# A change to a kernel

A Trainium2 kernel in raw Bass. Each change is traced through the code before it is run; then its result is given, and at the end why.

## The inputs

From the reference program:

~~~python
kernel_name = 'mk_adaln_ffn_d1_seqx_r4_9cc64b'
~~~

The reference program's inputs, by name, type and shape:

~~~text
x: float32 [64, 64, 512]
itok_B_0_7: int32 [64]
fside_8xS_0: float32 [8, 64]
L0_cond_weights: float32 [8, 64, 64]
L0_ffn_router_w: float32 [512, 8]
L0_ffn_router_b: float32 [8]
L0_ffn_expert_w: float32 [8, 512, 512]
L0_ffn_expert_b: float32 [8, 512]
L0_ffn_proj_w: float32 [512, 512]
L0_ffn_proj_b: float32 [512]
L0_ffn_norm_w: float32 [512]
~~~

## The kernel

This version passes the check below. Parts that the changes do not touch are left out, as marked.

~~~python
from contextlib import ExitStack
import concourse.bass as bass
from concourse import mybir
F32 = mybir.dt.float32
F32R = mybir.dt.float32r
F16 = mybir.dt.float16
BF16 = mybir.dt.bfloat16
I32 = mybir.dt.int32
U32 = mybir.dt.uint32
ALU = mybir.AluOpType
ACT = mybir.ActivationFunctionType
AX = mybir.AxisListType
P = 128
TOP_K = 2
RING = 4
LOG_P = 7
EPS = 1e-6
def run_tiles(eng, n, body, lead=1):
    for t in range(lead * RING):
        body(t, t % RING, t // RING)
    turns = (n - 1) // RING
    with eng.Fori(lead, turns) as turn:
        for s in range(RING):
            body(turn * RING + s, s, turn)
    for t in range(turns * RING, n):
        body(t, t % RING, turns)
def held_values(nc, eng, table, first, n, most):
    return nc.values_load_multi_w_load_instructions(table[0:1, bass.ds(first, n)], engines=[eng.engine],
                                                    min_val=0, max_val=most,
                                                    skip_runtime_bounds_check_because="the table is clamped on the chip")[1]
def from_tile(t, k):
    return not isinstance(t, int) or t >= k
def adaln_moe_ffn(nc, x, subject, side, cond_w, router_w, router_b, expert_w, expert_b, proj_w, proj_b, norm_w, out):
    B, C, T = x.shape
    E, _, D = cond_w.shape
    assert B * D % P == 0 and 2 * C == P and 2 * D == P and side.shape == (E, D)
    NT = B * D // P
    KC = T // P
    assert KC == RING and E == NT // RING == 8 and T == 512
    AHEAD = RING - 1
    SLOT_TILES = TOP_K * NT + E - 1
    LOCAL = NT
    NC = E * LOCAL
    assert SLOT_TILES % RING == RING - 1
    SHIFT_LOCAL = LOCAL.bit_length() - 1
    W_EXPERT = KC * T
    SHIFT_W, SHIFT_B = W_EXPERT.bit_length() - 1, T.bit_length() - 1
    MID = NT * P // 2
# ... lines 49 to 51 left out
    z_dram = nc.dram_tensor("z_rows", [NT * P, T], F32).ap()
    y_dram = nc.dram_tensor("expert_rows", [SLOT_TILES * P, T], F32).ap()
    base = (nc.sbuf_base + 63) // 64 * 64
    top = [base]
    def sb(name, shape, dt, at=None):
        size = 1
        for n in shape[1:]:
            size *= n
        size *= {F32: 4, F32R: 4, I32: 4, U32: 4, F16: 2, BF16: 2}[dt]
        size = (size + 31) // 32 * 32
        where = top[0] if at is None else at[0]
        if at is None:
            top[0] += size
        else:
            at[0] += size
        return nc.alloc_sbuf_tensor_at(name, shape, dt, offset=where).ap()
    w_at = top[0]
    w_hi = sb("w_hi", [P, E * W_EXPERT], F32R)
    w_lo = sb("w_lo", [P, E * W_EXPERT], F32R)
    eb_at = [top[0]]
    eb_all = sb("eb_all", [P, E * T], F32)
    x_hi = sb("x_hi", [P, RING, T], F32R, eb_at)
    x_lo = sb("x_lo", [P, RING, T], F32R, eb_at)
    rows = sb("rows", [P, 14, T], F32)
    X_RAW, Z_ROW, Z_T, W_RAW, Z_SLOT, Y_SLOT = 0, 4, 8, 10, 0, 4
    part_hi = sb("part_hi", [P, 2, T], F32R)
    part_lo = sb("part_lo", [P, 2, T], F32R)
    early_at = top[0]
    early = [early_at]
    cw_raw = sb("cw_raw", [P, E, D], F32, early)
    cw_parts = sb("cw_parts", [P, E, 2, D], F32R, early)
    bd = sb("bd", [P, RING, 2, P], F32R, early)
    oh_slot = sb("oh_slot", [P, RING * TOP_K, P], F16, early)
    oh_combo = sb("oh_combo", [P, RING * TOP_K, NC], F16, early)
    early_end = early[0]
    late = [early_at]
    p_hi = sb("p_hi", [P, KC * T], F32R, late)
    p_lo = sb("p_lo", [P, KC * T], F32R, late)
    top[0] = max(early_end, late[0])
    over = [w_at]
    ya = sb("ya", [P, RING, T], F32, over)
# ... lines 93 to 103 left out
    nw_all = sb("nw_all", [P, T], F32, over)
    ident = sb("ident", [P, P], F32)
    tri = sb("tri", [P, P], BF16)
    ones = sb("ones", [P, P], BF16)
    iota_combo = sb("iota_combo", [P, NC], F16)
    zeros_16 = sb("zeros_16", [P, P], F16)
    iota_e = sb("iota_e", [P, E], F32)
    iota_t = sb("iota_t", [P, SLOT_TILES], F32)
    token = sb("token", [P, NT], F32)
    subj = sb("subj", [P, B], I32)
    subj_f = sb("subj_f", [P, B], F32)
    side_t = sb("side_t", [P, E], F32)
    bias_sel = sb("bias_sel", [P, NT, E], F32)
    bias = sb("bias", [P, NT], F32)
    rw = sb("rw", [P, KC, E], F32)
    rb = sb("rb", [P, E], F32)
    lg = sb("lg", [P, RING, E], F32)
    v8 = sb("v8", [P, RING, 8], F32)
    i8 = sb("i8", [P, RING, 8], U32)
    idx_f = sb("idx_f", [P, RING, TOP_K], F32)
    oh_all = sb("oh_all", [P, NT, TOP_K, E], BF16)
    chosen = sb("chosen", [P, 1 + RING, E], BF16)
    chosen_sum = sb("chosen_sum", [P, E], F32)
    rank_sel = sb("rank_sel", [P, RING, TOP_K, E], F32)
    rank_all = sb("rank_all", [P, NT, TOP_K], F32)
    rank_i = sb("rank_i", [P, RING, TOP_K], I32)
    slot_i = sb("slot_i", [P, RING, TOP_K], I32)
    local_i = sb("local_i", [P, RING, TOP_K], I32)
    slot_f = sb("slot_f", [P, RING, TOP_K], F32)
# ... lines 133 to 137 left out
    cnt_i = sb("cnt_i", [P, E], I32)
# ... lines 139 to 148 left out
    b_off = sb("b_off", [1, 1 + SLOT_TILES], I32)
    base_sel = rows[:, Z_T, :].rearrange("p (t k e) -> p t k e", k=TOP_K, e=E)
    base_row = sb("base_row", [P, NT, TOP_K], F32)
    slot_row = sb("slot_row", [P, NT, TOP_K], I32)
    idx_ring = sb("idx_ring", [P, RING], I32)
    idx2_ring = sb("idx2_ring", [P, RING, TOP_K], I32)
    eps_c = sb("eps_c", [P, 1], F32)
    ssq = sb("ssq", [P, RING], F32)
    rms = sb("rms", [P, RING], F32)
    rinv = sb("rinv", [P, RING], F32)
    assert top[0] <= nc.sbuf_top, (top[0], nc.sbuf_top)
    with ExitStack() as ctx:
        bank = [ctx.enter_context(nc.psum_tensor(f"bank{i}", [P, T], F32)) for i in range(8)]
        ps_z, ps_zt = bank[0:2], bank[2:4]
        ps_logit, ps_rank, ps_table, ps_count = bank[4:8]
        ps_gt, ps_h = bank[0:2], bank[2:4]
        ps_ct, ps_o = bank[4:6], bank[6:8]
        def sem(name):
            return ctx.enter_context(nc.semaphore(name))
        x_loaded = [sem(f"x_loaded{s}") for s in range(RING)]
        w_loaded = [sem(f"w_loaded{s}") for s in range(RING)]
        z_stored = [sem(f"z_stored{s}") for s in range(RING)]
        zg_loaded = [sem(f"zg_loaded{s}") for s in range(RING)]
        y_stored = [sem(f"y_stored{s}") for s in range(RING)]
        ya_loaded = [sem(f"ya_loaded{s}") for s in range(RING)]
        yb_loaded = [sem(f"yb_loaded{s}") for s in range(RING)]
        xz_loaded = [sem(f"xz_loaded{s}") for s in range(RING)]
        o_stored = [sem(f"o_stored{s}") for s in range(RING)]
        subj_loaded, small_loaded, cw_loaded, eb_loaded, pn_loaded = (
            sem(n) for n in ("subj_loaded", "small_loaded", "cw_loaded", "eb_loaded", "pn_loaded"))
        ident_zero, consts_ready, bd_zero, chain0 = (sem(n) for n in ("ident_zero", "consts_ready", "bd_zero", "chain0"))
        cw_hi_done, cw_ready, bias_ready = (sem(n) for n in ("cw_hi_done", "cw_ready", "bias_ready"))
        bd_ready, x_hi_done, x_split = sem("bd_ready"), sem("x_hi_done"), sem("x_split")
        z_mm, z_ready, zt_mm, zt_ready, logit_mm = (sem(n) for n in ("z_mm", "z_ready", "zt_mm", "zt_ready", "logit_mm"))
        w_hi_done, w_lo_done = sem("w_hi_done"), sem("w_lo_done")
        logit_copied, chosen_ready, rank_mm, rank_read = (
            sem(n) for n in ("logit_copied", "chosen_ready", "rank_mm", "rank_read"))
        onehot_ready, table_mm = sem("onehot_ready"), sem("table_mm")
        dve_step = sem("dve_step")
        onehot_step, tail_step = sem("onehot_step"), sem("tail_step")
        sum_ready, count_mm, table_read, tiles_known, rows_known = (
            sem(n) for n in ("sum_ready", "count_mm", "table_read", "tiles_known", "rows_known"))
        gate_exp, gates_ready = sem("gate_exp"), sem("gates_ready")
        p_hi_done, p_lo_done = sem("p_hi_done"), sem("p_lo_done")
        idx_ready, g_tr, g_hi_done, g_split, h_mm, h_read, y_ready = (
            sem(n) for n in ("idx_ready", "g_tr", "g_hi_done", "g_split", "h_mm", "h_read", "y_ready"))
        idx2_ready, ca_done, c_done, c_tr, c_hi_done, c_split, o_mm, pb_step, yv_done, ssq_done, rms_done, rinv_done, n_done, o_done = (
            sem(n) for n in ("idx2_ready", "ca_done", "c_done", "c_tr", "c_hi_done", "c_split", "o_mm", "pb_step",
                             "yv_done", "ssq_done", "rms_done", "rinv_done", "n_done", "o_done"))
        passed_pool, passed_dve = sem("passed_pool"), sem("passed_dve")
        block = ctx.enter_context(nc.Block())
        @block.sync
        def _(sp):
# ... lines 202 to 204 left out
            with nc.allow_non_contiguous_dma("8 x 64 side table, turned on its way in"):
                for half in range(2):
                    sp.dma_start(side_t[half * D:(half + 1) * D, :], side.rearrange("e d -> d e")).then_inc(small_loaded, 16)
            sp.dma_start(rw[:, :, :], router_w.rearrange("(c k) e -> k c e", k=P)).then_inc(small_loaded, 16)
            sp.dma_start(rb[:, :], router_b.partition_broadcast(P)).then_inc(small_loaded, 16)
            W_LAG = 2
            def load_w(t, s):
                if from_tile(t, RING):
                    sp.wait_ge(w_lo_done, t - RING + 1)
                sp.dma_start(rows[:, W_RAW + s, :], w_rows[bass.ds(t * P, P), :]).then_inc(w_loaded[s], 16)
            def routing(t, s, turn):
                if from_tile(t, RING):
                    sp.wait_ge(x_split, t - RING + 1)
                sp.dma_start(rows[:, X_RAW + s, :], x_rows[bass.ds(t * P, P), :]).then_inc(x_loaded[s], 16)
                if from_tile(t, W_LAG):
                    load_w(t - W_LAG, (s - W_LAG) % RING)
# ... lines 221 to 223 left out
            for s in range(RING):
                sp.wait_ge(w_lo_done, NT - RING + s + 1)
                sp.dma_start(rows[:, W_RAW + s, :], proj_w[s * P:(s + 1) * P, :]).then_inc(w_loaded[s], 16)
            sp.wait_ge(z_mm, NT)
            sp.dma_start(eb_all[:, :], expert_b.rearrange("e f -> (e f)").partition_broadcast(P)).then_inc(eb_loaded, 16)
            def store_y(t, s, turn):
                sp.wait_ge(y_ready, t + 1)
                sp.dma_start(y_dram[bass.ds(t * P, P), :], rows[:, Y_SLOT + s, :]).then_inc(y_stored[s], 16)
            run_tiles(sp, SLOT_TILES, store_y)
            sp.wait_ge(h_mm, SLOT_TILES)
            sp.dma_start(pb_two[:, :], proj_b.partition_broadcast(2)).then_inc(pn_loaded, 16)
            sp.dma_start(nw_all[:, :], norm_w.partition_broadcast(P)).then_inc(pn_loaded, 16)
            def store_o(t, s):
                sp.wait_ge(o_done, t + 1)
                sp.dma_start(out_rows[bass.ds(t * P, P), :], o_row[:, s, :]).then_inc(o_stored[s], 16)
            def output(t, s, turn):
                if from_tile(t, RING):
                    sp.wait_ge(o_done, t - RING + 1)
                sp.dma_start(z_res[:, s, :], z_dram[bass.ds(t * P, P), :]).then_inc(xz_loaded[s], 16)
                sp.dma_start(x_res[:, s, :], x_rows[bass.ds(t * P, P), :]).then_inc(xz_loaded[s], 16)
                if from_tile(t, RING):
                    store_o(t - RING, s)
            run_tiles(sp, NT, output)
            for t in range(NT - RING, NT):
                store_o(t, t % RING)
            for s in range(RING):
                sp.wait_ge(o_stored[s], 16 * (NT // RING))
        @block.gpsimd
        def _(pool):
            g = nc.gpsimd
            def waited():
                pool.sem_inc(passed_pool, 1)
            g.memset(ident[:, :], 0.0).then_inc(ident_zero, 1)
            g.memset(tri[:, :], 1.0).then_inc(ident_zero, 1)
            g.memset(ones[:, :], 1.0).then_inc(consts_ready, 1)
            g.memset(eps_c[:, :], EPS).then_inc(consts_ready, 1)
            g.memset(zeros[:, :], 0.0).then_inc(consts_ready, 1)
            g.memset(chosen[:, 0, :], 0.0).then_inc(sum_ready, 1)
            g.memset(zeros_16[:, :], 0.0).then_inc(consts_ready, 1)
            g.iota(iota_combo[:, :], [[1, NC]], base=0, channel_multiplier=0,
                   allow_small_or_imprecise_dtypes=True).then_inc(consts_ready, 1)
            g.iota(iota_e[:, :], [[1, E]], base=0, channel_multiplier=0,
                   allow_small_or_imprecise_dtypes=True).then_inc(consts_ready, 1)
            g.iota(iota_t[:, :], [[1, SLOT_TILES]], base=0, channel_multiplier=0,
                   allow_small_or_imprecise_dtypes=True).then_inc(consts_ready, 1)
            g.iota(token[:, :], [[P, NT]], base=-MID, channel_multiplier=1,
                   allow_small_or_imprecise_dtypes=True).then_inc(consts_ready, 1)
            pool.wait_ge(ident_zero, 2)
            g.affine_select(out=ident[:, :], in_=ident[:, :], compare_op=ALU.not_equal, fill=1.0, base=0,
                            pattern=[[-1, P]], channel_multiplier=1).then_inc(consts_ready, 1)
            g.affine_select(out=tri[:, :], in_=tri[:, :], compare_op=ALU.is_gt, fill=0.0, base=0,
                            pattern=[[1, P]], channel_multiplier=-1).then_inc(consts_ready, 1)
            def w_lo_part(t, s, turn):
                pool.wait_ge(w_hi_done, t + 1)
                flat = bass.ds(t * T, T)
                g.tensor_tensor(w_lo[:, flat], rows[:, W_RAW + s, :], w_hi[:, flat].bitcast(F32),
                                ALU.subtract).then_inc(w_lo_done, 1)
# ... lines 281 to 287 left out
            def gather(t, s, turn):
                if s == 0:
                    combos[:] = held_values(nc, pool, combo_i, t, min(RING, SLOT_TILES - t) if isinstance(t, int) else RING, NC - 1)
                if from_tile(t, RING):
                    pool.wait_ge(zg_loaded[s], 16 * turn)
                    pool.wait_ge(g_tr, t - RING + 1)
                    waited()
                g.tensor_copy(idx_ring[:, s:s + 1], token_of[:, bass.ds(combos[s], 1)]).then_inc(idx_ready, 1)
                pool.wait_ge(idx_ready, t + 1)
                waited()
                g.indirect_dma_start(rows[:, Z_SLOT + s, :], None, z_dram[:, :],
                                     bass.IndirectOffsetOnAxis(idx_ring[:, s:s + 1], 0)).then_inc(zg_loaded[s], 16)
# ... lines 300 to 304 left out
            LAG = RING + 1
            def add_x(t, s):
                pool.wait_ge(n_done, t + 1)
                g.tensor_tensor(o_row[:, s, :], o_row[:, s, :], x_res[:, s, :], ALU.add).then_inc(o_done, 1)
            def output(t, s, turn):
                if from_tile(t, RING):
# ... lines 311 to 326 left out
        def _(act):
            a = nc.scalar
            act.wait_ge(cw_loaded, 32)
            a.activation(cw_parts[:, :, 0, :], cw_raw[:, :, :], ACT.Copy).then_inc(cw_hi_done, 1)
            act.wait_ge(bias_ready, 1)
            def x_hi_part(t, s, turn):
                act.wait_ge(x_loaded[s], 16 * (turn + 1))
                if from_tile(t, RING):
                    act.wait_ge(z_mm, t - RING + 1)
                a.activation(x_hi[:, s, :], rows[:, X_RAW + s, :], ACT.Copy).then_inc(x_hi_done, 1)
            def turned(t, s):
                act.wait_ge(zt_mm, t + 1)
                if from_tile(t, 2):
                    act.wait_ge(logit_mm, t - 1)
                a.activation(rows[:, Z_T + s % 2, :], ps_zt[s % 2][:, :], ACT.Copy).then_inc(zt_ready, 1)
            for t in range(AHEAD):
                x_hi_part(t, t, 0)
            def routing(t, s, turn):
                if not isinstance(t, int) or t + AHEAD < NT:
                    x_hi_part(t + AHEAD, (s + AHEAD) % RING, turn + (s + AHEAD) // RING)
                act.wait_ge(z_mm, t + 1)
                if from_tile(t, RING):
                    act.wait_ge(z_stored[s], 16 * turn)
                    act.wait_ge(zt_mm, t - RING + 1)
                a.activation(rows[:, Z_ROW + s, :], ps_z[s % 2][:, :], ACT.Identity,
                             bias=bias[:, bass.ds(t, 1)]).then_inc(z_ready, 1)
                act.wait_ge(w_loaded[s], 16 * (turn + 1))
                a.activation(w_hi[:, bass.ds(t * T, T)], rows[:, W_RAW + s, :], ACT.Copy).then_inc(w_hi_done, 1)
                act.wait_ge(z_ready, t + 1)
                act.dma_start(z_dram[bass.ds(t * P, P), :], rows[:, Z_ROW + s, :]).then_inc(z_stored[s], 16)
                turned(t, s)
            run_tiles(act, NT, routing)
            act.wait_ge(dve_step, NT // RING * 9)
            a.activation(gates[:, :, 1], gap[:, :], ACT.Exp).then_inc(gate_exp, 1)
            act.wait_ge(table_mm, RING * TOP_K + NT * TOP_K)
            act.wait_ge(x_split, NT)
            for s in range(RING):
                act.wait_ge(w_loaded[s], 16 * (NT // RING + 1))
                a.activation(p_hi[:, s * T:(s + 1) * T], rows[:, W_RAW + s, :], ACT.Copy).then_inc(p_hi_done, 1)
            def silu(t, s):
                act.wait_ge(h_read, t + 1)
                a.activation(rows[:, Y_SLOT + s, :], rows[:, Y_SLOT + s, :], ACT.Silu).then_inc(y_ready, 1)
            def expert(t, s, turn):
                act.wait_ge(g_tr, t + 1)
                if from_tile(t, 2):
                    act.wait_ge(h_mm, t - 1)
                a.activation(part_hi[:, s % 2, :], ps_gt[s % 2][:, :], ACT.Copy).then_inc(g_hi_done, 1)
                if from_tile(t, 1):
                    silu(t - 1, (s + 3) % RING)
# ... lines 376 to 379 left out
            def scale_a(t, s, turn):
                act.wait_ge(ya_loaded[s], 16 * (turn + 1))
                if from_tile(t, 2):
                    act.wait_ge(c_tr, t - 1)
                a.activation(comb[:, s % 2, :], ya[:, s, :], ACT.Copy,
                             scale=gates[:, bass.ds(t, 1), 0]).then_inc(ca_done, 1)
            def rms_of(t, s):
                act.wait_ge(yv_done, t + 1)
                a.activation(junk[:, :], yv[:, s % 2, :], ACT.Square, accum_out=ssq[:, s:s + 1]).then_inc(ssq_done, 1)
                act.wait_ge(ssq_done, t + 1)
                a.activation(rms[:, s:s + 1], ssq[:, s:s + 1], ACT.Sqrt, bias=eps_c[:, :], scale=1.0 / T).then_inc(rms_done, 1)
            scale_a(0, 0, 0)
            def output(t, s, turn):
                if not (isinstance(t, int) and t == NT - 1):
                    scale_a(t + 1, (s + 1) % RING, turn + (s + 1) // RING)
                act.wait_ge(c_tr, t + 1)
                if from_tile(t, 2):
                    act.wait_ge(o_mm, t - 1)
                a.activation(part_hi[:, s % 2, :], ps_ct[s % 2][:, :], ACT.Copy).then_inc(c_hi_done, 1)
                if from_tile(t, 1):
                    rms_of(t - 1, (s + 3) % RING)
            run_tiles(act, NT, output)
            rms_of(NT - 1, (NT - 1) % RING)
        @block.vector
        def _(dve):
            v = nc.vector
            def waited():
                dve.sem_inc(passed_dve, 1)
            v.memset(bd[:, :, :, :].bitcast(F32), 0.0).then_inc(bd_zero, 1)
            dve.wait_ge(cw_hi_done, 1)
            v.tensor_tensor(cw_parts[:, :, 1, :], cw_raw[:, :, :], cw_parts[:, :, 0, :].bitcast(F32),
                            ALU.subtract).then_inc(cw_ready, 2)
            dve.wait_ge(subj_loaded, 16)
            v.tensor_scalar(subj[:, :], subj[:, :], 0.0, float(E - 1), ALU.max, ALU.min).then_inc(chain0, 1)
            dve.wait_ge(chain0, 1)
            v.tensor_copy(subj_f[:, :], subj[:, :]).then_inc(chain0, 1)
            dve.wait_ge(chain0, 2)
            dve.wait_ge(consts_ready, 10)
            for half in range(2):
                lane = slice(half * D, (half + 1) * D)
                mine = subj_f.rearrange("p (t h) -> p h t", h=2)[lane, half, :]
                v.tensor_tensor(bias_sel[lane, :, :], mine.unsqueeze(2).to_broadcast([D, NT, E]),
                                iota_e[lane, :].unsqueeze(1).to_broadcast([D, NT, E]), ALU.is_equal).then_inc(chain0, 1)
            dve.wait_ge(chain0, 4)
            dve.wait_ge(small_loaded, 64)
            v.tensor_tensor(bias_sel[:, :, :], bias_sel[:, :, :], side_t[:, :].unsqueeze(1).to_broadcast([P, NT, E]),
                            ALU.mult).then_inc(chain0, 1)
            dve.wait_ge(chain0, 5)
            v.tensor_reduce(bias[:, :], bias_sel[:, :, :], AX.X, ALU.add).then_inc(bias_ready, 1)
            STEPS = 9
            def x_lo_part(t, s):
                dve.wait_ge(x_hi_done, t + 1)
                v.tensor_tensor(x_lo[:, s, :], rows[:, X_RAW + s, :], x_hi[:, s, :].bitcast(F32),
                                ALU.subtract).then_inc(x_split, 1)
            def choose(grp):
                done = grp * STEPS
                dve.wait_ge(logit_mm, (grp + 1) * RING)
                v.tensor_tensor(lg[:, :, :], ps_logit[:, 0:RING * E].rearrange("p (t e) -> p t e", e=E),
                                rb[:, :].unsqueeze(1).to_broadcast([P, RING, E]), ALU.add).then_inc(logit_copied, 1)
                dve.wait_ge(logit_copied, grp + 1)
                waited()
                for j in range(RING):
                    m = v.max(v8[:, j, :], lg[:, j, :])
                m.then_inc(dve_step, 1)
                dve.wait_ge(dve_step, done + 1)
                waited()
                for j in range(RING):
                    m = v.max_index(i8[:, j, :], v8[:, j, :], lg[:, j, :])
                m.then_inc(dve_step, 1)
                v.tensor_tensor(gap[:, bass.ds(grp * RING, RING)], v8[:, :, 1], v8[:, :, 0], ALU.subtract).then_inc(dve_step, 1)
                dve.wait_ge(dve_step, done + 3)
                v.tensor_copy(idx_f[:, :, :], i8[:, :, 0:TOP_K]).then_inc(dve_step, 1)
                dve.wait_ge(dve_step, done + 4)
                v.tensor_tensor(oh_all[:, bass.ds(grp * RING, RING), :, :],
                                idx_f[:, :, :].unsqueeze(3).to_broadcast([P, RING, TOP_K, E]),
                                iota_e[:, :].unsqueeze(1).unsqueeze(1).to_broadcast([P, RING, TOP_K, E]),
                                ALU.is_equal).then_inc(dve_step, 1)
                dve.wait_ge(dve_step, done + 5)
                oh = oh_all[:, bass.ds(grp * RING, RING), :, :]
                v.tensor_tensor(chosen[:, 1:1 + RING, :], oh[:, :, 0, :], oh[:, :, 1, :], ALU.add).then_inc(chosen_ready, 1)
            def place(grp):
                done = grp * STEPS
                dve.wait_ge(rank_mm, grp + 1)
                v.tensor_tensor(rank_sel[:, :, :, :], oh_all[:, bass.ds(grp * RING, RING), :, :],
                                ps_rank[:, 0:RING * E].rearrange("p (t e) -> p t e", e=E).unsqueeze(2).to_broadcast([P, RING, TOP_K, E]),
                                ALU.mult).then_inc(rank_read, 1)
                v.tensor_reduce(chosen_sum[:, :], chosen[:, :, :].rearrange("p t e -> p e t"), AX.X, ALU.add).then_inc(dve_step, 1)
                dve.wait_ge(rank_read, grp + 1)
                v.tensor_reduce(rank_all[:, bass.ds(grp * RING, RING), :], rank_sel[:, :, :, :], AX.X, ALU.add).then_inc(dve_step, 1)
                dve.wait_ge(dve_step, done + 7)
                v.tensor_copy(chosen[:, 0, :], chosen_sum[:, :]).then_inc(sum_ready, 1)
                v.tensor_copy(rank_i[:, :, :], rank_all[:, bass.ds(grp * RING, RING), :]).then_inc(dve_step, 1)
                dve.wait_ge(dve_step, done + 8)
                v.tensor_scalar(slot_i[:, :, :], rank_i[:, :, :], P - 1, None, ALU.bitwise_and)
                m = v.tensor_scalar(local_i[:, :, :], rank_i[:, :, :], LOG_P, None, ALU.arith_shift_right)
                m.then_inc(dve_step, 1)
                dve.wait_ge(dve_step, done + 9)
                v.tensor_copy(slot_f[:, :, :], slot_i[:, :, :]).then_inc(onehot_step, 1)
                v.scalar_tensor_tensor(combo_f[:, :, :], idx_f[:, :, :], float(LOCAL), local_i[:, :, :],
                                       ALU.mult, ALU.add).then_inc(onehot_step, 1)
            def one_hots(grp, first):
                if first == 0:
                    dve.wait_ge(onehot_step, 2 * (grp + 1))
                for n in range(first, first + HALF):
                    j, k = n // TOP_K, n % TOP_K
                    seq = grp * (RING * TOP_K) + n
                    dve.wait_ge(table_mm, seq + 1)
                    v.tensor_scalar(oh_slot[:, n, :], iota_combo[:, 0:P], slot_f[:, j, k:k + 1],
                                    token[:, bass.ds(grp * RING + j, 1)], ALU.is_equal, ALU.mult)
                    v.tensor_scalar(oh_combo[:, n, :], iota_combo[:, :], combo_f[:, j, k:k + 1], None,
                                    ALU.is_equal).then_inc(onehot_ready, 1)
            who = []
            def subject_weights(t, s, mine):
                if from_tile(t, RING):
                    dve.wait_ge(z_mm, t - RING + 1)
                for half in range(2):
                    lane = slice(half * C, (half + 1) * C)
                    weights = cw_parts.rearrange("p e h d -> p e (h d)")[lane, bass.ds(mine[half], 1), :]
                    v.tensor_copy(bd[lane, s, :, half * D:(half + 1) * D],
                                  weights.rearrange("p e (h d) -> p (e h) d", h=2).bitcast(F32)).then_inc(bd_ready, 1)
            dve.wait_ge(cw_ready, 2)
            dve.wait_ge(bd_zero, 1)
            def operands(t, s, subjects):
                subject_weights(t, s, subjects)
                x_lo_part(t, s)
            HALF = RING * TOP_K // 2
            who[:] = held_values(nc, dve, subj, 0, 4, E - 1)
            operands(0, 0, who[0:2])
            operands(1, 1, who[2:4])
            def routing(t, s, turn):
                if s == 0:
                    who[:] = held_values(nc, dve, subj, 2 * t + 4, min(2 * RING, B - 2 * t - 4) if isinstance(t, int) else 2 * RING, E - 1)
                if not isinstance(t, int) or t + 2 < NT:
                    operands(t + 2, (s + 2) % RING, who[2 * s:2 * s + 2])
                if s == 0 and from_tile(t, 2 * RING):
                    one_hots(turn - 2, HALF)
                if from_tile(t, RING):
                    if s == 1:
                        choose(turn - 1)
                    if s == 2:
                        place(turn - 1)
                    if s == 3:
                        one_hots(turn - 1, 0)
            run_tiles(dve, NT, routing, lead=2)
            last = NT // RING - 1
            one_hots(last - 1, HALF)
            choose(last)
            place(last)
            one_hots(last, 0)
            one_hots(last, HALF)
            dve.wait_ge(count_mm, 1)
            n_tail = [0]
            def link(ins):
                n_tail[0] += 1
                ins.then_inc(tail_step, 1)
                dve.wait_ge(tail_step, n_tail[0])
            link(v.memset(b_off[:, :], 0))
            link(v.tensor_scalar(cnt_i[:, :], ps_count[:, 0:E], float(P - 1), None, ALU.add))
            link(v.tensor_scalar(tiles_i[:, :], cnt_i[:, :], LOG_P, None, ALU.arith_shift_right))
            link(v.tensor_copy(tiles_f[:, :], tiles_i[:, :]))
            link(v.tensor_tensor_scan(tiles_incl[:, :], tiles_f[:, :], zeros[:, :], 0.0, ALU.add, ALU.add))
            link(v.tensor_scalar(step_e[:, :], tiles_f[:, :], -1.0, float(LOCAL), ALU.mult, ALU.add))
            shape = [1, SLOT_TILES, E]
            link(v.tensor_tensor(passed[:, :, :], tiles_incl[0:1, :].unsqueeze(1).to_broadcast(shape),
                                 iota_t[0:1, :].unsqueeze(2).to_broadcast(shape), ALU.is_le))
            link(v.tensor_tensor(passed[:, :, :], passed[:, :, :], step_e[0:1, :].unsqueeze(1).to_broadcast(shape), ALU.mult))
            link(v.tensor_reduce(combo_row[:, :], passed[:, :, :], AX.X, ALU.add))
            link(v.tensor_tensor(combo_row[:, :], combo_row[:, :], iota_t[0:1, :], ALU.add))
            link(v.tensor_scalar(combo_i[:, :], combo_row[:, :], float(NC - 1), None, ALU.min))
            link(v.tensor_scalar(w_off[:, :], combo_i[:, :], SHIFT_LOCAL, SHIFT_W, ALU.arith_shift_right, ALU.arith_shift_left))
            v.tensor_scalar(b_off[:, 1:1 + SLOT_TILES], combo_i[:, :], SHIFT_LOCAL, SHIFT_B, ALU.arith_shift_right, ALU.arith_shift_left).then_inc(tiles_known, 1)
            dve.wait_ge(table_mm, RING * TOP_K + NT * TOP_K)
            v.tensor_scalar(token_of[:, :], ps_table[:, 0:NC], float(MID), None, ALU.add).then_inc(table_read, 1)
            link(v.tensor_tensor(tiles_excl[:, :], tiles_incl[:, :], tiles_f[:, :], ALU.subtract))
            dve.wait_ge(logit_mm, NT)
            link(v.tensor_tensor(base_sel, oh_all[:, :, :, :], tiles_excl[:, :].unsqueeze(1).unsqueeze(1).to_broadcast([P, NT, TOP_K, E]), ALU.mult))
            link(v.tensor_reduce(base_row[:, :, :], base_sel, AX.X, ALU.add))
            v.scalar_tensor_tensor(slot_row[:, :, :], base_row[:, :, :], float(P), rank_all[:, :, :], ALU.mult, ALU.add).then_inc(rows_known, 1)
            dve.wait_ge(gate_exp, 1)
            link(v.tensor_scalar(gate_den[:, :], gates[:, :, 1], 1.0, None, ALU.add))
# ... lines 560 to 568 left out
            def h_bias(t, s, turn, which):
                dve.wait_ge(h_mm, t + 1)
                if from_tile(t, RING):
                    dve.wait_ge(y_stored[s], 16 * turn)
                v.tensor_tensor(rows[:, Y_SLOT + s, :], ps_h[s % 2][:, :], eb_all[:, bass.ds(which, T)],
                                ALU.add).then_inc(h_read, 1)
            def expert(t, s, turn):
                if s == 0:
                    offs[:] = held_values(nc, dve, b_off, t, RING, (E - 1) * T)
                dve.wait_ge(g_hi_done, t + 1)
                v.tensor_tensor(part_lo[:, s % 2, :], ps_gt[s % 2][:, :], part_hi[:, s % 2, :].bitcast(F32),
                                ALU.subtract).then_inc(g_split, 1)
                if from_tile(t, 1):
                    h_bias(t - 1, (s + 3) % RING, turn if s else turn - 1, offs[s])
            run_tiles(dve, SLOT_TILES, expert, lead=2)
            h_bias(SLOT_TILES - 1, (SLOT_TILES - 1) % RING, (SLOT_TILES - 1) // RING, offs[SLOT_TILES % RING])
            def add_b(t, s, turn):
                dve.wait_ge(ca_done, t + 1)
                dve.wait_ge(yb_loaded[s], 16 * (turn + 1))
                v.scalar_tensor_tensor(comb[:, s % 2, :], yb[:, s, :], gates[:, bass.ds(t, 1), 1], comb[:, s % 2, :],
                                       ALU.mult, ALU.add).then_inc(c_done, 1)
            def residual(t, s, turn):
                dve.wait_ge(o_mm, t + 1)
                dve.wait_ge(xz_loaded[s], 32 * (turn + 1))
                if from_tile(t, 2):
                    dve.wait_ge(n_done, t - 1)
                v.tensor_tensor(yv[:, s % 2, :], ps_o[s % 2][:, :], z_res[:, s, :], ALU.add).then_inc(yv_done, 1)
            def normalise(t, s, turn):
                dve.wait_ge(rms_done, t + 1)
                v.reciprocal(rinv[:, s:s + 1], rms[:, s:s + 1]).then_inc(rinv_done, 1)
                dve.wait_ge(rinv_done, t + 1)
                if from_tile(t, RING):
                    dve.wait_ge(o_stored[s], 16 * turn)
                v.scalar_tensor_tensor(o_row[:, s, :], yv[:, s % 2, :], rinv[:, s:s + 1], nw_all[:, :],
                                       ALU.mult, ALU.mult).then_inc(n_done, 1)
# ... lines 604 to 609 left out
            dve.wait_ge(pb_step, 4)
            v.tensor_scalar(pb_two[:, :], pb_two[:, :], ident[0:2, 1:2], None, ALU.mult).then_inc(pb_step, 1)
            dve.wait_ge(pb_step, 5)
            v.scalar_tensor_tensor(pb_parts[0:2, :], pb_hi[:, :].bitcast(F32), ident[0:2, 0:1], pb_two[:, :],
                                   ALU.mult, ALU.add).then_inc(pb_step, 1)
            add_b(0, 0, 0)
            def output(t, s, turn):
                if not (isinstance(t, int) and t == NT - 1):
                    add_b(t + 1, (s + 1) % RING, turn + (s + 1) // RING)
                dve.wait_ge(c_hi_done, t + 1)
                v.tensor_tensor(part_lo[:, s % 2, :], ps_ct[s % 2][:, :], part_hi[:, s % 2, :].bitcast(F32),
                                ALU.subtract).then_inc(c_split, 1)
                if from_tile(t, 1):
                    residual(t - 1, (s + 3) % RING, turn if s else turn - 1)
                if from_tile(t, 2):
                    normalise(t - 2, (s + 2) % RING, turn if s >= 2 else turn - 1)
# ... lines 626 to 630 left out
        def _(pe):
            m = nc.tensor
            def products(dst, lhs_hi, lhs_lo, rhs, start=True):
                n = len(rhs)
                for c in range(n):
                    rhs_hi, rhs_lo = rhs[c]
                    m.matmul(dst, lhs_hi[c], rhs_hi, start=(c == 0 and start), stop=False)
                    m.matmul(dst, lhs_hi[c], rhs_lo, start=False, stop=False)
                    last = m.matmul(dst, lhs_lo[c], rhs_hi, start=False, stop=(c == n - 1))
                return last
            def z_product(t, s):
                pe.wait_ge(x_split, t + 1)
                pe.wait_ge(bd_ready, 2 * (t + 1))
                if from_tile(t, 2):
                    pe.wait_ge(z_ready, t - 1)
                products(ps_z[s % 2][:, :], [bd[:, s, 0, :]], [bd[:, s, 1, :]],
                         [(x_hi[:, s, :], x_lo[:, s, :])]).then_inc(z_mm, 1)
            def ranks(grp):
                pe.wait_ge(chosen_ready, grp + 1)
                pe.wait_ge(sum_ready, grp + 1)
                dst = ps_rank[:, 0:RING * E]
                m.matmul(dst, tri[:, :], chosen[:, 1:1 + RING, :].rearrange("p t e -> p (t e)"), start=True, stop=False)
                for j in range(RING):
                    n = RING - j
                    last = m.matmul(ps_rank[:, j * E:RING * E].rearrange("p (t e) -> p t e", e=E), ones[:, :],
                                    chosen[:, j, :].unsqueeze(1).to_broadcast([P, n, E]), start=False, stop=(j == RING - 1))
                last.then_inc(rank_mm, 1)
            def table(grp, first):
                for n in range(first, first + RING * TOP_K // 2):
                    seq = grp * (RING * TOP_K) + n
                    pe.wait_ge(onehot_ready, seq + 1)
                    final = isinstance(grp, int) and grp == NT // RING - 1 and n == RING * TOP_K - 1
                    m.matmul(ps_table[:, 0:NC], oh_slot[:, n, :], oh_combo[:, n, :], start=False, stop=final,
                             skip_group_check=True).then_inc(table_mm, 1)
            pe.wait_ge(consts_ready, 10)
            pe.wait_ge(small_loaded, 64)
            z_product(0, 0)
            m.matmul(ps_table[:, 0:NC], zeros_16[:, :], iota_combo[:, :], start=True, stop=False,
                     skip_group_check=True).then_inc(table_mm, RING * TOP_K)
            def routing(t, s, turn):
                if not (isinstance(t, int) and t == NT - 1):
                    z_product(t + 1, (s + 1) % RING)
                pe.wait_ge(z_ready, t + 1)
                if from_tile(t, 2):
                    pe.wait_ge(zt_ready, t - 1)
                for c in range(KC):
                    tr = m.transpose(ps_zt[s % 2][:, c * P:(c + 1) * P], rows[:, Z_ROW + s, c * P:(c + 1) * P], ident[:, :])
                tr.then_inc(zt_mm, 1)
                if s == 0 and from_tile(t, 2 * RING):
                    table(turn - 2, 0)
                if s == 1 and from_tile(t, 2 * RING):
                    table(turn - 2, RING * TOP_K // 2)
                if s == 2 and from_tile(t, RING):
                    ranks(turn - 1)
                if from_tile(t, 1):
                    logits(t - 1, (s + 3) % RING, turn)
            def logits(t, s, turn):
                pe.wait_ge(zt_ready, t + 1)
                if s == 0 and from_tile(t, RING - 1):
                    pe.wait_ge(logit_copied, turn)
                for c in range(KC):
                    mm = m.matmul(ps_logit[:, s * E:(s + 1) * E], rows[:, Z_T + s % 2, c * P:(c + 1) * P], rw[:, c, :],
                                  start=(c == 0), stop=(c == KC - 1))
                mm.then_inc(logit_mm, 1)
            run_tiles(pe, NT, routing, lead=2)
            logits(NT - 1, (NT - 1) % RING, NT // RING - 1)
            last = NT // RING - 1
            ranks(last)
            pe.wait_ge(sum_ready, last + 2)
            m.matmul(ps_count[:, 0:E], ones[:, :], chosen[:, 0, :], start=True, stop=True).then_inc(count_mm, 1)
            for grp in (last - 1, last):
                for first in (0, RING * TOP_K // 2):
                    table(grp, first)
            pe.wait_ge(w_lo_done, NT)
            pe.wait_ge(tiles_known, 1)
            def turn_rows(t, s, turn):
                pe.wait_ge(zg_loaded[s], 16 * (turn + 1))
                if from_tile(t, 2):
                    pe.wait_ge(g_split, t - 1)
                for c in range(KC):
                    tr = m.transpose(ps_gt[s % 2][:, c * P:(c + 1) * P], rows[:, Z_SLOT + s, c * P:(c + 1) * P], ident[:, :])
                tr.then_inc(g_tr, 1)
            ats = []
            turn_rows(0, 0, 0)
            def expert(t, s, turn):
# ... lines 716 to 720 left out
                at = ats[s]
                pe.wait_ge(g_split, t + 1)
                if from_tile(t, 2):
                    pe.wait_ge(h_read, t - 1)
                cols = [slice(c * P, (c + 1) * P) for c in range(KC)]
                products(ps_h[s % 2][:, :], [part_hi[:, s % 2, c] for c in cols], [part_lo[:, s % 2, c] for c in cols],
                         [(w_hi[:, bass.ds(at + c * T, T)], w_lo[:, bass.ds(at + c * T, T)]) for c in range(KC)]).then_inc(h_mm, 1)
            run_tiles(pe, SLOT_TILES, expert)
            pe.wait_ge(p_lo_done, KC)
            def turn_comb(t, s):
                pe.wait_ge(c_done, t + 1)
                if from_tile(t, 2):
                    pe.wait_ge(c_split, t - 1)
                for c in range(KC):
                    tr = m.transpose(ps_ct[s % 2][:, c * P:(c + 1) * P], comb[:, s % 2, c * P:(c + 1) * P], ident[:, :])
                tr.then_inc(c_tr, 1)
            turn_comb(0, 0)
            pe.wait_ge(pb_step, 6)
            def output(t, s, turn):
                if not (isinstance(t, int) and t == NT - 1):
                    turn_comb(t + 1, (s + 1) % RING)
                pe.wait_ge(c_split, t + 1)
                if from_tile(t, 2):
                    pe.wait_ge(yv_done, t - 1)
                cols = [slice(c * P, (c + 1) * P) for c in range(KC)]
                m.matmul(ps_o[s % 2][:, :], ones_r[:, :], pb_parts[:, :], start=True, stop=False)
                products(ps_o[s % 2][:, :], [part_hi[:, s % 2, c] for c in cols], [part_lo[:, s % 2, c] for c in cols],
                         [(p_hi[:, c * T:(c + 1) * T], p_lo[:, c * T:(c + 1) * T]) for c in range(KC)], start=False).then_inc(o_mm, 1)
            run_tiles(pe, NT, output)
_INS = ['x', 'itok_B_0_7', 'fside_8xS_0', 'L0_cond_weights', 'L0_ffn_router_w', 'L0_ffn_router_b', 'L0_ffn_expert_w',
        'L0_ffn_expert_b', 'L0_ffn_proj_w', 'L0_ffn_proj_b', 'L0_ffn_norm_w']
_OUTS = [((64, 64, 512), 'float32')]
def kernel(**inputs):
# ... lines 754 to 759 left out
    for name in _INS:
        a = _np.ascontiguousarray(inputs[name])
        arrays[f"in_{name}_dram"] = a
        args.append(nc.dram_tensor(f"in_{name}_dram", a.shape, _mybir.dt.from_np(a.dtype), kind="ExternalInput").ap())
    for i, (shape, dtype) in enumerate(_OUTS):
        dt = _mybir.dt.from_np(_np.dtype(dtype))
        args.append(nc.dram_tensor(f"out_{i}_dram", shape, dt, kind="ExternalOutput").ap())
# ... lines 767 to 771 left out
~~~

## The check

Each version is built for the chip and then run in the instruction-level simulator with its race detector on. The run must end, and the outputs must be finite and agree with the reference within bounds. A version can fail by a data race, a semaphore race, a deadlock, NaN or inf, wrong values, a read of memory that it has not written, or a refusal by the build. The simulator fills memory that was never written with NaN and refuses most reads of bytes that still belong to an earlier tile.

## Change 1, to the kernel above

~~~diff
--- before.py
+++ after.py
@@ -74,6 +74,7 @@
     x_lo = sb("x_lo", [P, RING, T], F32R, eb_at)
     rows = sb("rows", [P, 14, T], F32)
     X_RAW, Z_ROW, Z_T, W_RAW, Z_SLOT, Y_SLOT = 0, 4, 8, 10, 0, 4
+    lg_t = sb("lg_t", [P, RING * P], F32, [top[0]])
     part_hi = sb("part_hi", [P, 2, T], F32R)
     part_lo = sb("part_lo", [P, 2, T], F32R)
     early_at = top[0]
@@ -160,7 +161,9 @@
     with ExitStack() as ctx:
         bank = [ctx.enter_context(nc.psum_tensor(f"bank{i}", [P, T], F32)) for i in range(8)]
         ps_z, ps_zt = bank[0:2], bank[2:4]
-        ps_logit, ps_rank, ps_table, ps_count = bank[4:8]
+        ps_logit, ps_rank, ps_table = bank[4:7]
+        ps_turned = bank[7]
+        ps_count = ps_rank[:, P:P + E]
         ps_gt, ps_h = bank[0:2], bank[2:4]
         ps_ct, ps_o = bank[4:6], bank[6:8]
         def sem(name):
@@ -181,8 +184,8 @@
         bd_ready, x_hi_done, x_split = sem("bd_ready"), sem("x_hi_done"), sem("x_split")
         z_mm, z_ready, zt_mm, zt_ready, logit_mm = (sem(n) for n in ("z_mm", "z_ready", "zt_mm", "zt_ready", "logit_mm"))
         w_hi_done, w_lo_done = sem("w_hi_done"), sem("w_lo_done")
-        logit_copied, chosen_ready, rank_mm, rank_read = (
-            sem(n) for n in ("logit_copied", "chosen_ready", "rank_mm", "rank_read"))
+        logit_out, logit_turned, logit_copied, chosen_ready, rank_mm, rank_read = (
+            sem(n) for n in ("logit_out", "logit_turned", "logit_copied", "chosen_ready", "rank_mm", "rank_read"))
         onehot_ready, table_mm = sem("onehot_ready"), sem("table_mm")
         dve_step = sem("dve_step")
         onehot_step, tail_step = sem("onehot_step"), sem("tail_step")
@@ -257,6 +260,7 @@
             g.memset(tri[:, :], 1.0).then_inc(ident_zero, 1)
             g.memset(ones[:, :], 1.0).then_inc(consts_ready, 1)
             g.memset(eps_c[:, :], EPS).then_inc(consts_ready, 1)
+            g.memset(lg_t[:, :], 0.0).then_inc(consts_ready, 1)
             g.memset(zeros[:, :], 0.0).then_inc(consts_ready, 1)
             g.memset(chosen[:, 0, :], 0.0).then_inc(sum_ready, 1)
             g.memset(zeros_16[:, :], 0.0).then_inc(consts_ready, 1)
@@ -339,6 +343,11 @@
                 if from_tile(t, 2):
                     act.wait_ge(logit_mm, t - 1)
                 a.activation(rows[:, Z_T + s % 2, :], ps_zt[s % 2][:, :], ACT.Copy).then_inc(zt_ready, 1)
+            def logits_out(grp):
+                act.wait_ge(logit_mm, (grp + 1) * RING)
+                if not isinstance(grp, int) or grp:
+                    act.wait_ge(logit_turned, grp)
+                a.activation(lg_t[0:E, :], ps_logit[0:E, :], ACT.Copy).then_inc(logit_out, 1)
             for t in range(AHEAD):
                 x_hi_part(t, t, 0)
             def routing(t, s, turn):
@@ -355,7 +364,10 @@
                 act.wait_ge(z_ready, t + 1)
                 act.dma_start(z_dram[bass.ds(t * P, P), :], rows[:, Z_ROW + s, :]).then_inc(z_stored[s], 16)
                 turned(t, s)
-            run_tiles(act, NT, routing)
+                if s == 0 and from_tile(t, RING):
+                    logits_out(turn - 1)
+            run_tiles(act, NT, routing, lead=2)
+            logits_out(NT // RING - 1)
             act.wait_ge(dve_step, NT // RING * 9)
             a.activation(gates[:, :, 1], gap[:, :], ACT.Exp).then_inc(gate_exp, 1)
             act.wait_ge(table_mm, RING * TOP_K + NT * TOP_K)
@@ -414,7 +426,7 @@
             dve.wait_ge(chain0, 1)
             v.tensor_copy(subj_f[:, :], subj[:, :]).then_inc(chain0, 1)
             dve.wait_ge(chain0, 2)
-            dve.wait_ge(consts_ready, 10)
+            dve.wait_ge(consts_ready, 11)
             for half in range(2):
                 lane = slice(half * D, (half + 1) * D)
                 mine = subj_f.rearrange("p (t h) -> p h t", h=2)[lane, half, :]
@@ -433,8 +445,8 @@
                                 ALU.subtract).then_inc(x_split, 1)
             def choose(grp):
                 done = grp * STEPS
-                dve.wait_ge(logit_mm, (grp + 1) * RING)
-                v.tensor_tensor(lg[:, :, :], ps_logit[:, 0:RING * E].rearrange("p (t e) -> p t e", e=E),
+                dve.wait_ge(logit_turned, grp + 1)
+                v.tensor_tensor(lg[:, :, :], ps_turned[:, :].rearrange("p (t e) -> p t e", e=P)[:, :, 0:E],
                                 rb[:, :].unsqueeze(1).to_broadcast([P, RING, E]), ALU.add).then_inc(logit_copied, 1)
                 dve.wait_ge(logit_copied, grp + 1)
                 waited()
@@ -511,17 +523,15 @@
                     who[:] = held_values(nc, dve, subj, 2 * t + 4, min(2 * RING, B - 2 * t - 4) if isinstance(t, int) else 2 * RING, E - 1)
                 if not isinstance(t, int) or t + 2 < NT:
                     operands(t + 2, (s + 2) % RING, who[2 * s:2 * s + 2])
-                if s == 0 and from_tile(t, 2 * RING):
-                    one_hots(turn - 2, HALF)
-                if from_tile(t, RING):
-                    if s == 1:
-                        choose(turn - 1)
-                    if s == 2:
-                        place(turn - 1)
-                    if s == 3:
-                        one_hots(turn - 1, 0)
+                if s < 2 and from_tile(t, 2 * RING):
+                    one_hots(turn - 2, s * HALF)
+                if s == 2 and from_tile(t, RING):
+                    choose(turn - 1)
+                if s == 3 and from_tile(t, RING):
+                    place(turn - 1)
             run_tiles(dve, NT, routing, lead=2)
             last = NT // RING - 1
+            one_hots(last - 1, 0)
             one_hots(last - 1, HALF)
             choose(last)
             place(last)
@@ -534,7 +544,7 @@
                 ins.then_inc(tail_step, 1)
                 dve.wait_ge(tail_step, n_tail[0])
             link(v.memset(b_off[:, :], 0))
-            link(v.tensor_scalar(cnt_i[:, :], ps_count[:, 0:E], float(P - 1), None, ALU.add))
+            link(v.tensor_scalar(cnt_i[:, :], ps_count, float(P - 1), None, ALU.add))
             link(v.tensor_scalar(tiles_i[:, :], cnt_i[:, :], LOG_P, None, ALU.arith_shift_right))
             link(v.tensor_copy(tiles_f[:, :], tiles_i[:, :]))
             link(v.tensor_tensor_scan(tiles_incl[:, :], tiles_f[:, :], zeros[:, :], 0.0, ALU.add, ALU.add))
@@ -662,7 +672,7 @@
                     final = isinstance(grp, int) and grp == NT // RING - 1 and n == RING * TOP_K - 1
                     m.matmul(ps_table[:, 0:NC], oh_slot[:, n, :], oh_combo[:, n, :], start=False, stop=final,
                              skip_group_check=True).then_inc(table_mm, 1)
-            pe.wait_ge(consts_ready, 10)
+            pe.wait_ge(consts_ready, 11)
             pe.wait_ge(small_loaded, 64)
             z_product(0, 0)
             m.matmul(ps_table[:, 0:NC], zeros_16[:, :], iota_combo[:, :], start=True, stop=False,
@@ -676,28 +686,36 @@
                 for c in range(KC):
                     tr = m.transpose(ps_zt[s % 2][:, c * P:(c + 1) * P], rows[:, Z_ROW + s, c * P:(c + 1) * P], ident[:, :])
                 tr.then_inc(zt_mm, 1)
-                if s == 0 and from_tile(t, 2 * RING):
-                    table(turn - 2, 0)
-                if s == 1 and from_tile(t, 2 * RING):
-                    table(turn - 2, RING * TOP_K // 2)
-                if s == 2 and from_tile(t, RING):
+                if s == 1 and from_tile(t, RING):
+                    turn_logits(turn - 1)
+                if s in (1, 2) and from_tile(t, 2 * RING):
+                    table(turn - 2, (s - 1) * RING * TOP_K // 2)
+                if s == 3 and from_tile(t, RING):
                     ranks(turn - 1)
                 if from_tile(t, 1):
                     logits(t - 1, (s + 3) % RING, turn)
             def logits(t, s, turn):
                 pe.wait_ge(zt_ready, t + 1)
                 if s == 0 and from_tile(t, RING - 1):
-                    pe.wait_ge(logit_copied, turn)
+                    pe.wait_ge(logit_out, turn)
                 for c in range(KC):
-                    mm = m.matmul(ps_logit[:, s * E:(s + 1) * E], rows[:, Z_T + s % 2, c * P:(c + 1) * P], rw[:, c, :],
+                    mm = m.matmul(ps_logit[0:E, s * P:(s + 1) * P], rw[:, c, :], rows[:, Z_T + s % 2, c * P:(c + 1) * P],
                                   start=(c == 0), stop=(c == KC - 1))
                 mm.then_inc(logit_mm, 1)
+            def turn_logits(grp):
+                pe.wait_ge(logit_out, grp + 1)
+                if not isinstance(grp, int) or grp:
+                    pe.wait_ge(logit_copied, grp)
+                for j in range(RING):
+                    tr = m.transpose(ps_turned[:, j * P:(j + 1) * P], lg_t[:, j * P:(j + 1) * P], ident[:, :])
+                tr.then_inc(logit_turned, 1)
             run_tiles(pe, NT, routing, lead=2)
             logits(NT - 1, (NT - 1) % RING, NT // RING - 1)
             last = NT // RING - 1
+            turn_logits(last)
             ranks(last)
             pe.wait_ge(sum_ready, last + 2)
-            m.matmul(ps_count[:, 0:E], ones[:, :], chosen[:, 0, :], start=True, stop=True).then_inc(count_mm, 1)
+            m.matmul(ps_count, ones[:, :], chosen[:, 0, :], start=True, stop=True).then_inc(count_mm, 1)
             for grp in (last - 1, last):
                 for first in (0, RING * TOP_K // 2):
                     table(grp, first)
~~~

### Trace

**Step 1. The diff in order.**
- `lg_t` [128, 512] F32 (2048 bytes per partition) is placed at `[top[0]]`, a throwaway list, so it lies under `part_hi` (4096 bytes).
- PSUM: bank 7 becomes `ps_turned`; `ps_count` becomes columns 128:136 of `ps_rank` (bank 5).
- New semaphores `logit_out`, `logit_turned`.
- Pool memsets `lg_t`, adding one `consts_ready`; the DVE and PE waits go from 10 to 11.
- ACT gains `logits_out` and uses lead=2.
- `choose` reads `ps_turned`; DVE moves `one_hots`, `choose`, `place` to slots 0/1, 2, 3, and the tail gains `one_hots(last - 1, 0)`.
- PE swaps the logit operands (output [8, 128] per tile), adds `turn_logits`, and moves `table` and `ranks`.

**Step 2. Who else uses the bytes of `lg_t`?** The printed writers of `part_hi` are ACT in `expert` and `output`. ACT reaches them after `act.wait_ge(dve_step, NT // RING * 9)`, which is 72. Step 72 belongs to `place(7)`, behind `choose(7)`, which waited `logit_turned` for 8. All transposes that read `lg_t` have therefore finished before `part_hi` is written. The list `[top[0]]` does not advance `top`, so the space total is unchanged. This alias closes on the `dve_step` wait.

**Step 3. Are rows 8..127 of `lg_t` defined, and does the memset race with ACT?** The transpose reads all 128 partitions, while ACT writes only `lg_t[0:E, :]`. The memset fills the rest with zero. Counting `consts_ready`: ones, eps_c, lg_t, zeros, zeros_16, four iotas and two affine_selects make 11. PE waits 11 before any matmul, and ACT's first `logits_out` waits `logit_mm` 4, so the memset precedes ACT's write transitively. Rows 8..127 stay zero through routing, because every later write in that phase covers 0:8. A transpose by identity therefore meets no NaN.

**Step 4. Shapes of the swapped product.** Stationary is `rw[:, c, :]`, [128, 8]; moving is Z_T chunk c, [128 features, 128 tokens]. The Trainium skill's tensor-engine page gives `lhsT.T @ rhs`, so the output is [8 experts, 128 tokens], in `ps_logit[0:E, s*128:(s+1)*128]`. Four tiles fill 512 columns, one bank. Each `start` clears bits of the bank but leaves the data of earlier, finished tiles, as the PSUM page states. ACT reads [8, 512] into `lg_t[0:8]`. The transpose of block j gives [tokens, 128] in which columns 0:8 are the logits. `choose` views `ps_turned` as [128, 4, 128] and takes `[:, :, 0:E]`, [128, 4, 8], matching `lg` and `rb`. The values are the same logits, and operand dtypes are all F32.

**Step 5. Can ACT, PE and DVE collide on bank 4, bank 7 or `lg_t`?** Bank 4: ACT's read waits `logit_mm` (grp+1)*4. The next group's first write, `logits` with s == 0, waits `logit_out` for `turn`: for t=4, turn 1, group 0 has been read. For t=16, turn 4, groups 0..3 have been read. `lg_t`: ACT for group g waits `logit_turned` g, so transposes of g-1 are done. Bank 7: `turn_logits(g)` waits `logit_copied` g, so `choose(g-1)` has read; `choose(g)` waits `logit_turned` g+1. Only the last transpose increments, and the skill says matmuls complete in program order. Both directions of each buffer have a wait.

**Step 6. `ps_count` in the rank bank.** The count matmul clears bits in bank 5 and shares it with the DVE read of ranks. PE first waits `sum_ready` `last + 2` = 9. The count is 1 from Pool plus 8 from `place`. In `place(7)` that copy follows `dve.wait_ge(rank_read, grp + 1)`, so the rank read has finished. DVE reads `ps_count` after `count_mm`. Nothing writes ranks afterwards, and `ps_ct` on bank 5 comes much later, in the output phase. No collision remains.

**Step 7. First trips, for deadlock.** NT = 32; the lead covers t 0..7, the loop turns 2..6, the tail t 28..31.
- t=4: PE transposes tile 4, then `logits(3, 3)`, giving `logit_mm` 4. It needs `zt_ready` 4, already given. ACT does `turned(4)`, then `logits_out(0)`, whose wait for 4 is met.
- t=5: PE `turn_logits(0)` needs `logit_out` 1, which ACT gave before tile 5; then `logits(4, 0)`.
- t=6: DVE `operands(8)`, then `choose(0)` needing `logit_turned` 1.
- t=7: PE has issued `z_product(8)`, needing `operands(8)`, then `ranks(0)` needing `choose(0)`. DVE `place(0)` needs `rank_mm` 1.

`operands(9)` in DVE t=7 needs `x_hi_done` 10, from ACT routing 6, which needs z_mm 7 and zt_mm 7, all before `ranks(0)`. No cycle appears.

**Step 8. Middle trip, turn 4.** DVE s=0 runs `one_hots(2, 0)`: `onehot_step` 6 was given by `place(2)` in turn 3. Its `table_mm` wait starts at 17, meaning 8 initial plus 9, so the first matmul of group 1 is done; `table(1, ...)` ran in PE turn 3. PE s=1 runs `table(2, 0)`, s=2 `table(2, 4)`, each one tile after DVE's production. DVE s=2 `choose(3)` overwrites `idx_f` only after `place(2)` used it, and `place(3)` at s=3 overwrites `slot_f` and `combo_f` after `one_hots(2, 4)` at s=1. `place(3)` needs `ranks(3)`, on PE at s=3. Per group `dve_step` still rises by 9 in the same order.

**Step 9. Tail.** DVE turn 7 does `one_hots(5, 0)`, `one_hots(5, 4)`, `choose(6)`, `place(6)`. Then group 6 halves, `choose(7)`, `place(7)`, group 7 halves: every group once. Group 6 one-hots need `table(5)`, issued by PE in turn 7. PE after the loop: `logits(31)`, `turn_logits(7)` needing `logit_out` 8 from ACT's final `logits_out(7)`, and `logit_copied` 7 from `choose(6)`. Then `ranks(7)`, count, `table(6)`, `table(7)`. `one_hots(7, 0)` waits for `table(6)`, which PE reaches after count, and count needs only `place(7)`. The queue drains.

**Step 10. Neighbours and legality.** ACT reads PSUM and writes SBUF in F32; Pool writes only SBUF; DVE has one PSUM input in `choose`. Z_T reuse still waits `logit_mm` t-1. `base_sel` over Z_T still waits `logit_mm` NT. Each new semaphore has one incrementing engine. Parts of Pool and ACT are left out; they cannot be judged.

**Step 11. Forecast.** No fault follows from the printed lines. The riskiest access is ACT's first `part_hi` write over `lg_t`, closed by `act.wait_ge(dve_step, NT // RING * 9)`; next is the count in bank 5, closed by `sum_ready` 9. The version is expected to pass.

Verdict before the run: it passes the check (chance of passing: 90 in 100).

### Result

The version passed the check.

## Why change 1 passed

A near version failed with a data race:

~~~text
RaceCondition: Single-core race (core 0)
WRITE(lg_t_92) without proper synchronization with prior op WRITE(rows_54) that updates x_loaded0 to 48, but this WRITE only waited on x_loaded0 >= 32. The prior op is SDMA packets on HWDGE queue of SP (qSPDynamicHW) engines 0,1,2,3,4,5,6,7,8,9,10,11,12,13,14,15 (#21 on engine 0).
Prior Instruction I-176 :  SP DMACopy out=[dt.float32@rows_54_set:[[7168, 128], [1, 512]], R64[SP_bcreg0_lo:SP_bcreg0_hi]] in=[dt.float32@in_x_dram_set:R[SP_tmp_174][[512, 128], [1, 512]], R64[SP_bcreg0_lo:SP_bcreg0_hi]] queue=qSPDynamicHW mode=Copy oob_is_err=True cce_op=AluOpType.bypass single_packet=False ant_dge_precooked=True  update:S[x_loaded0]+=16
[cut]
~~~

From that version to this one (the hunks that bear on the fault; 7 others are left out):

~~~diff
--- before.py
+++ after.py
@@ -75,4 +75,5 @@
     rows = sb("rows", [P, 14, T], F32)
     X_RAW, Z_ROW, Z_T, W_RAW, Z_SLOT, Y_SLOT = 0, 4, 8, 10, 0, 4
+    lg_t = sb("lg_t", [P, RING * P], F32, [top[0]])
     part_hi = sb("part_hi", [P, 2, T], F32R)
     part_lo = sb("part_lo", [P, 2, T], F32R)
@@ -118,5 +119,4 @@
     rw = sb("rw", [P, KC, E], F32)
     rb = sb("rb", [P, E], F32)
-    lg_t = sb("lg_t", [E, RING * P], F32, eb_at)
     lg = sb("lg", [P, RING, E], F32)
     v8 = sb("v8", [P, RING, 8], F32)
~~~

The change adds a buffer by aliasing, so the risk is who else uses those bytes. `lg_t` at `[top[0]]` occupies the first 2048 bytes of `part_hi`. No printed DMA lands there, and ACT first writes `part_hi` after `act.wait_ge(dve_step, NT // RING * 9)`, that is 72. Step 72 comes from `place(7)`, behind `choose(7)` and `logit_turned` 8, so every transpose has read `lg_t`.

The near version put `lg_t` at `eb_at`, after `x_hi` and `x_lo`. Those take 8192 bytes each, 16384 together, exactly the size of `eb_all`. `eb_at` therefore ended where `rows` begins, and the 2048-byte `lg_t` lay on `X_RAW` slot 0. The message names this pair: `WRITE(lg_t_92)` against the SP DMA's `WRITE(rows_54)`, which takes `x_loaded0` to 48, the load of tile 8. The `lg_t` write, likely ACT's `logits_out(0)` in routing 4, had waited only for 32, tile 4's load. The wait for 48 stands in `x_hi_part(8)`, in routing 5.

The deciding rule, from the message, is that a write must be ordered after an earlier write to the same bytes. The new address removes the overlap; no wait was added against that load.

On a chip. No chip run of this version is shown, and a pass in the simulator leaves that open.

The trace in hindsight. Step 2 decided it: it named the bytes under `lg_t` and the `dve_step` 72 that keeps later `part_hi` writes behind the transposes. Step 7 overstates one need: for `operands(9)` it says "which needs z_mm 7 and zt_mm 7". That holds for routing 6 as a whole, but `x_hi_part(9)` opens routing 6 and itself waits `z_mm` 6; reaching it takes `zt_mm` 6 from `turned(5)`. The conclusion of no cycle stands. The pass settles, for the simulator, the doubts over the bank 5 sharing, the lead=2 schedule and the left-out Pool and ACT parts. Step 2 relied on printed writers of `part_hi` only.

To carry over. When a change places a new buffer over existing bytes, add up the offset to see which buffer and slot lie under it, then find the wait or drain that orders each of its writers, DMA loads included, against the new accesses, and each of its readers against the new writes.
